# A change to a kernel

A Trainium2 kernel in Tile for eight cores. Each change is traced through the code before it is run; then its result is given, and at the end why.

## The inputs

From the reference program:

~~~python
kernel_name = 'mk_prb_d1_jaxref_r8_cf0fcd'
_drawn_inputs = setup_float32
def setup_float32(seed: int=0):
    np.random.seed(seed)
    _w = jnp.asarray
    def _L0_attn_setup():
        import jax, jax.numpy as jnp
        import numpy as np
        N_HEAD = 16
        NEG_INF = jnp.finfo(jnp.float32).min
        key = jax.random.key(0)
        k1, k2, k3, k4 = jax.random.split(key, 4)
        B, T, C = (4, 256, 128)
        x = jax.random.normal(k1, (B, T, C), dtype=jnp.float32)
        w_attn = jax.random.normal(k2, (C, 3 * C), dtype=jnp.float32) * C ** (-0.5)
        w_proj = jax.random.normal(k3, (C, C), dtype=jnp.float32) * C ** (-0.5)
        decay_raw = jax.random.normal(k4, (N_HEAD,), dtype=jnp.float32)
        return {'x': x, 'w_attn': w_attn, 'w_proj': w_proj, 'decay_raw': decay_raw}
    _L0_attn_in = _L0_attn_setup()
    def _L0_ffn_setup():
        import jax, jax.numpy as jnp
        import numpy as np
        B, T, D = (2, 256, 128)
        E, DFF, TOPK = (8, 512, 2)
        TEMPERATURE = 1.0
        key = jax.random.key(0)
        k_x, k_w1, k_w2, k_r = jax.random.split(key, 4)
        x = jax.random.normal(k_x, (B, T, D), dtype=jnp.float32)
        W1 = jax.random.normal(k_w1, (E, DFF, D), dtype=jnp.float32) * 0.02
        W2 = jax.random.normal(k_w2, (E, D, DFF), dtype=jnp.float32) * 0.02
        Wr = jax.random.normal(k_r, (E, D), dtype=jnp.float32) * 0.02
        return {'x': x, 'W1': W1, 'W2': W2, 'Wr': Wr}
    _L0_ffn_in = _L0_ffn_setup()
    _d = {'L0_attn_x': _L0_attn_in['x'], 'L0_attn_w_attn': _L0_attn_in['w_attn'], 'L0_attn_w_proj': _L0_attn_in['w_proj'], 'L0_attn_decay_raw': _L0_attn_in['decay_raw'], 'L0_ffn_W1': _L0_ffn_in['W1'], 'L0_ffn_W2': _L0_ffn_in['W2'], 'L0_ffn_Wr': _L0_ffn_in['Wr']}
    _x0 = _d['L0_attn_x']
    _d['L0_attn_x'] = jax.random.normal(jax.random.fold_in(jax.random.key(0), 1), (8, 512, 128), dtype=_x0.dtype)
    del _x0
    return _d
def setup_float32(seed=0):
    import zlib
    import numpy as np
    out = dict(_drawn_inputs(seed))
    spreads = {}
    factors = {}
    for name, (base, spread) in spreads.items():
        noise = np.random.default_rng([zlib.crc32(name.encode()), seed]).standard_normal(out[name].shape)
        drawn = base * np.exp(spread * noise) if base else spread * noise
        out[name] = jnp.asarray(drawn.astype(out[name].dtype))
    for name, factor in factors.items():
        out[name] = (out[name] * factor).astype(out[name].dtype)
    return out
def setup_inputs():
    return {k: jnp.asarray(v).astype(jnp.bfloat16) for k, v in setup_float32(0).items()}
~~~

## The kernel

This version passes the check below.

~~~python
import concourse.bass as bass
import concourse.tile as tile
from concourse import mybir
from concourse.libnrt import PhysicalAddress, get_dma_mask_from_physical, logical_to_physical_core_id
from concourse.masks import make_identity
F32 = mybir.dt.float32
BF16 = mybir.dt.bfloat16
ACT = mybir.ActivationFunctionType
ALU = mybir.AluOpType
AX = mybir.AxisListType
GROUP = [list(range(8))]
POOL, DVE, ACTE, PE = mybir.EngineType.Pool, mybir.EngineType.DVE, mybir.EngineType.Activation, mybir.EngineType.PE
CAP = 112
def input_shard_spec():
    all8 = ("core_a", "core_b", "hbm")
    return {
        "L0_attn_x": (all8, None, None),
        "L0_ffn_W1": (all8, None, None),
        "L0_ffn_W2": (all8, None, None),
        "L0_attn_decay_raw": (all8,),
    }
def kernel(tc, ins, outs):
    nc = tc.nc
    x_d, wa_d, wp_d = ins["L0_attn_x"], ins["L0_attn_w_attn"], ins["L0_attn_w_proj"]
    dec_d, w1_d, w2_d, wr_d = ins["L0_attn_decay_raw"], ins["L0_ffn_W1"], ins["L0_ffn_W2"], ins["L0_ffn_Wr"]
    out_d = outs[0]
    SCALE = float(8 ** -0.5)
    with tc.sbuf_pool(name="const", bufs=1) as cp, \
         tc.sbuf_pool(name="work", bufs=3) as wk, \
         tc.psum_pool(name="big", bufs=2) as pbig, \
         tc.psum_pool(name="acc", bufs=2) as pacc, \
         tc.psum_pool(name="yps", bufs=1) as pyp, \
         tc.tile_pool(name="dram", bufs=1, space=bass.MemoryType.DRAM) as dp, \
         tc.manual_schedule(engines={POOL, DVE, ACTE, PE}):
        nc.scalar.preload_act_table_set("natural_log_exp_and_others")
        x = cp.tile([128, 4, 128], BF16, name="x")
        nc.sync.dma_start(out=x[:], in_=x_d[0].rearrange("(p t) d -> p t d", t=4))
        dec = cp.tile([128, 2], BF16, name="dec")
        nc.scalar.dma_start(out=dec[:], in_=dec_d[:].unsqueeze(0).to_broadcast([128, 2]))
        wa = cp.tile([128, 384], BF16, name="wa")
        nc.sync.dma_start(out=wa[:], in_=wa_d[:, :])
        w1 = cp.tile([128, 4, 128], BF16, name="w1")
        nc.sync.dma_start(out=w1[:], in_=w1_d[0].rearrange("(t p) d -> p t d", p=128))
        w2 = cp.tile([128, 512], BF16, name="w2")
        nc.sync.dma_start(out=w2[:], in_=w2_d[0])
        wr = cp.tile([8, 128], BF16, name="wr")
        nc.sync.dma_start(out=wr[:], in_=wr_d[:, :])
        wp = cp.tile([128, 128], BF16, name="wp")
        nc.sync.dma_start(out=wp[:], in_=wp_d[:, :])
        dist = cp.tile([128, 512], F32, name="dist")
        nc.gpsimd.iota(dist[:], pattern=[[1, 512]], base=0, channel_multiplier=-1,
                       allow_small_or_imprecise_dtypes=True)
        ident = cp.tile([128, 128], BF16, name="ident")
        make_identity(nc, ident[:])
        hmask = cp.tile([128, 16], F32, name="hmask")
        nc.gpsimd.memset(hmask[:], 1.0)
        nc.gpsimd.affine_select(out=hmask[:], in_=hmask[:], compare_op=ALU.is_ge, fill=0.0, base=0,
                                pattern=[[-8, 16]], channel_multiplier=1)
        nc.gpsimd.affine_select(out=hmask[:], in_=hmask[:], compare_op=ALU.is_ge, fill=0.0, base=7,
                                pattern=[[8, 16]], channel_multiplier=-1)
        ones = cp.tile([128, 128], BF16, name="ones")
        nc.gpsimd.memset(ones[:], 1.0)
        tri = cp.tile([128, 128], BF16, name="tri")
        nc.gpsimd.affine_select(out=tri[:], in_=ones[:], compare_op=ALU.is_ge, fill=0.0, base=0,
                                pattern=[[1, 128]], channel_multiplier=-1)
        va = cp.tile([128, 4, 16, 9], BF16, name="va")
        nc.gpsimd.memset(va[:], 1.0)
        nc.vector.tensor_scalar(dist[:], dist[:], 0.0, None, op0=ALU.max)
        lg = cp.tile([128, 512], F32, name="lg")
        nc.scalar.activation(lg[:], dist[:], ACT.Ln, bias=1.0)
        sp = cp.tile([128, 2], F32, name="sp")
        sp2 = cp.tile([128, 2], F32, name="sp2")
        sp3 = cp.tile([128, 2], F32, name="sp3")
        dcy = cp.tile([128, 2], F32, name="dcy")
        tmine = [cp.tile([128, 512], BF16, name=f"tmine{j}") for j in range(2)]
        toep = [cp.tile([128, 8, 512], BF16, name=f"toep{j}") for j in range(2)]
        wmine = cp.tile([128, 1024], BF16, name="wmine")
        wall = cp.tile([128, 8, 1024], BF16, name="wall")
        every = cp.tile([128, 8, 512], BF16, name="every")
        st = cp.tile([128, 4, 6], F32, name="st")
        mv = cp.tile([128, 4, 2], F32, name="mv")
        for t in range(4):
            nc.vector.bn_stats(st[:, t, :], x[:, t, :])
        for t in range(4):
            nc.vector.bn_aggr(mv[:, t, :], st[:, t, :])
        ve = cp.tile([128, 4], F32, name="ve")
        nc.vector.tensor_scalar(ve[:], mv[:, :, 1], 1e-5, None, op0=ALU.add)
        nc.vector.scalar_tensor_tensor(sp[:], dec[:], -1.0, dec[:], op0=ALU.mult, op1=ALU.min)
        lnv = cp.tile([128, 4], F32, name="lnv")
        nc.scalar.activation(lnv[:], ve[:], ACT.Ln)
        rstd = cp.tile([128, 4], F32, name="rstd")
        nc.scalar.activation(rstd[:], lnv[:], ACT.Exp, scale=-0.5)
        nc.scalar.activation(sp2[:], sp[:], ACT.Exp)
        nc.scalar.activation(sp3[:], sp2[:], ACT.Ln, bias=1.0)
        xn = cp.tile([128, 4, 128], BF16, name="xn")
        for t in range(4):
            nc.vector.tensor_scalar(xn[:, t, :], x[:, t, :], mv[:, t, 0:1], rstd[:, t:t + 1],
                                    op0=ALU.subtract, op1=ALU.mult)
        nc.vector.scalar_tensor_tensor(dcy[:], dec[:], 0.0, sp3[:], op0=ALU.max, op1=ALU.add)
        def decay_table(j):
            u = wk.tile([128, 512], F32, name="u")
            nc.scalar.activation(u[:], lg[:], ACT.Ln, bias=1.0, scale=dcy[:, j:j + 1])
            nc.scalar.activation(tmine[j][:], u[:], ACT.Exp, scale=-1.0)
            nc.gpsimd.affine_select(out=tmine[j][:, 0:128], in_=tmine[j][:, 0:128],
                                    compare_op=ALU.is_ge, fill=0.0, base=0,
                                    pattern=[[1, 128]], channel_multiplier=-1)
        decay_table(0)
        pt = pacc.tile([128, 1024], BF16, name="acc")
        for f in range(4):
            nc.tensor.transpose(pt[:, f * 128:(f + 1) * 128], w1[:, f, :], ident[:])
        for f in range(4):
            nc.tensor.transpose(pt[:, 512 + f * 128:512 + (f + 1) * 128], w2[:, f * 128:(f + 1) * 128], ident[:])
        pxt = pacc.tile([128, 512], BF16, name="acc")
        for t in range(4):
            nc.tensor.transpose(pxt[:, t * 128:(t + 1) * 128], xn[:, t, :], ident[:])
        xnT = cp.tile([128, 512], BF16, name="xnT")
        nc.vector.tensor_copy(xnT[:].rearrange("d (p t) -> d t p", t=4), pxt[:].rearrange("d (t p) -> d t p", t=4))
        xnT4 = xnT[:].rearrange("d (p t) -> d t p", t=4)
        ps = pbig.tile([128, 2, 512], F32, name="big")
        nc.tensor.matmul(ps[:, 0, :], wa[:, 128:256], xnT[:], start=True, stop=True)
        nc.tensor.matmul(ps[:, 1, :], wa[:, 0:128], xnT[:], start=True, stop=True)
        kT = cp.tile([128, 512], BF16, name="kT")
        nc.vector.tensor_copy(kT[:], ps[:, 0, :])
        qT = cp.tile([128, 512], BF16, name="qT")
        nc.scalar.copy(qT[:], ps[:, 1, :])
        heads = [2 * i + j for j in range(2) for i in range(8)]
        km = {}
        def mask_k(n):
            for h in heads[n:n + 2]:
                km[h] = cp.tile([128, 512], BF16, name=f"km{h}")
                nc.vector.tensor_scalar(km[h][:], kT[:], hmask[:, h:h + 1], None, op0=ALU.mult)
        mask_k(0)
        decay_table(1)
        nc.scalar.copy(wmine[:], pt[:])
        SH = {}
        yp = [pyp.tile([128, 2, 16, 9], F32, name=f"yp{i}") for i in range(2)]
        e_of, p_of = {}, {}
        def score(q, n):
            hs = heads[4 * q:4 * q + 4]
            s = pbig.tile([128, 2, 512], F32, name="big")
            if n < 4:
                for jj in range(2):
                    h = hs[2 * (n // 2) + jj]
                    if n % 2 == 0:
                        nc.tensor.matmul(s[:, jj, :], km[h][:, 0:128], qT[:], start=True, stop=True)
                    else:
                        nc.tensor.matmul(s[:, jj, 0:384], km[h][:, 128:256], qT[:, 128:512], start=True, stop=True)
                        nc.tensor.matmul(s[:, jj, 384:512], km[h][:, 384:512], qT[:, 384:512], start=True, stop=True)
            else:
                for jj in range(4):
                    nc.tensor.matmul(s[:, jj // 2, (jj % 2) * 256:(jj % 2) * 256 + 256], km[hs[jj]][:, 256:384],
                                     qT[:, 256:512], start=True, stop=True)
            e = wk.tile([128, 2, 512], BF16, name="e", bufs=8)
            nc.scalar.activation(e[:], s[:], ACT.Exp, scale=SCALE)
            e_of[q, n] = e
        def weigh(q, n):
            tp = toep[q // 2]
            e = e_of[q, n]
            p = wk.tile([128, 2, 512], BF16, name="p", bufs=12)
            p_of[q, n] = p
            i0 = 4 * (q % 2) + 2 * (n // 2)
            if n == 4:
                i0 = 4 * (q % 2)
                nc.vector.tensor_tensor(p[:].rearrange("p a (b c) -> p (a b) c", b=2), e[:].rearrange("p a (b c) -> p (a b) c", b=2),
                                        tp[:, i0:i0 + 4, 0:256], op=ALU.mult)
            elif n % 2 == 0:
                nc.vector.tensor_tensor(p[:], e[:], tp[:, i0:i0 + 2, :], op=ALU.mult)
            else:
                nc.vector.tensor_tensor(p[:, :, 0:384], e[:, :, 0:384], tp[:, i0:i0 + 2, 0:384], op=ALU.mult)
                nc.vector.tensor_tensor(p[:, :, 384:512], e[:, :, 384:512], tp[:, i0:i0 + 2, 0:128], op=ALU.mult)
        def attend(q, i):
            h = heads[4 * q + i]
            pa, pb, pc = p_of[q, 2 * (i // 2)], p_of[q, 2 * (i // 2) + 1], p_of[q, 4]
            jj = i % 2
            for qt in range(4):
                for ki in range(qt + 1):
                    d = (qt - ki) * 128
                    if ki == 0:
                        lt = pa[:, jj, d:d + 128]
                    elif ki == 1:
                        lt = pb[:, jj, d:d + 128]
                    elif ki == 2:
                        lt = pc[:, i // 2, (i % 2) * 256 + d:(i % 2) * 256 + d + 128]
                    else:
                        lt = pb[:, jj, 384:512]
                    nc.tensor.matmul(yp[qt // 2][:, qt % 2, h, :], lt, va[:, ki, h, :], start=(ki == 0), stop=(ki == qt))
        def v_proj():
            pv = pacc.tile([128, 4, 128], F32, name="acc")
            for t in range(4):
                nc.tensor.matmul(pv[:, t, :], xnT[:, t * 128:(t + 1) * 128], wa[:, 256:384], start=True, stop=True)
            nc.vector.tensor_copy(va[:, :, :, 0:8], pv[:].rearrange("p t (h d) -> p t h d", h=16))
        iot = cp.tile([128, 8, CAP], BF16, name="iot")
        iop = cp.tile([128, 1], F32, name="iop")
        lgt = cp.tile([128, 4, 8], F32, name="lgt")
        mk = cp.tile([128, 4, 8], BF16, name="mk")
        gate = cp.tile([128, 4, 8], BF16, name="gate")
        posm = cp.tile([128, 4, 8], BF16, name="posm")
        G = [cp.tile([128, 8, CAP], BF16, name=f"G{t}") for t in range(4)]
        GT = cp.tile([128, 4, 8, 128], BF16, name="GT")
        posb = cp.tile([128, 4, 8, 128], BF16, name="posb")
        xg = [cp.tile([128, 8, CAP], BF16, name=f"xg{q}") for q in range(2)]
        gsl = cp.tile([128, 2, 8], F32, name="gsl")
        pos_d = dp.tile([32, 128], BF16, name="pos_d")
        def route_logits():
            pw = pacc.tile([128, 8], BF16, name="acc")
            nc.tensor.transpose(pw[:], wr[:], ident[0:8, 0:8])
            wrT = cp.tile([128, 8], BF16, name="wrT")
            nc.vector.tensor_copy(wrT[:], pw[:])
            plg = pacc.tile([128, 4, 8], F32, name="acc")
            for t in range(4):
                nc.tensor.matmul(plg[:, t, :], xnT4[:, t, :], wrT[:], start=True, stop=True)
            nc.vector.tensor_copy(lgt[:], plg[:])
        def route_top2():
            m8 = cp.tile([128, 4, 8], F32, name="m8")
            for t in range(4):
                nc.vector.max(m8[:, t, :], lgt[:, t, :])
            el = cp.tile([128, 4, 8], F32, name="el")
            nc.vector.tensor_tensor(mk[:], lgt[:], m8[:, :, 1:2].to_broadcast([128, 4, 8]), op=ALU.is_ge)
            nc.vector.tensor_tensor(el[:], lgt[:], m8[:, :, 0:1].to_broadcast([128, 4, 8]), op=ALU.subtract)
            SH["el"] = el
        def route_pos():
            pp = pacc.tile([128, 2, 2, 8], F32, name="acc")
            nc.tensor.matmul(pp[:].rearrange("p q t e -> p (q t e)"), tri[:], mk[:].rearrange("p t e -> p (t e)"), start=True, stop=False)
            nc.tensor.matmul(pp[:, :, 1, :], ones[:], mk[:].rearrange("p (q t) e -> p q t e", q=2)[:, :, 0, :], start=False, stop=True)
            nc.vector.tensor_tensor(posm[:], pp[:].rearrange("p q t e -> p (q t) e"), mk[:], op=ALU.mult)
            ptp = pacc.tile([32, 128], BF16, name="acc")
            nc.tensor.transpose(ptp[:], posm[:].rearrange("p t e -> p (t e)"), ident[:])
            pst = cp.tile([32, 128], BF16, name="pst")
            nc.vector.tensor_copy(pst[:], ptp[:])
            nc.sync.dma_start(out=pos_d[:], in_=pst[:])
            nc.sync.dma_start(out=posb[0:CAP].rearrange("p t e k -> p (t e k)"),
                              in_=pos_d[:].rearrange("a b -> (a b)").unsqueeze(0).to_broadcast([CAP, 4096]))
        def route_gate():
            el = SH["el"]
            ee = cp.tile([128, 4, 8], F32, name="ee")
            nc.scalar.activation(ee[:], el[:], ACT.Exp)
            nc.vector.tensor_tensor(ee[:], ee[:], mk[:], op=ALU.mult)
            gs = cp.tile([128, 4], F32, name="gs")
            nc.vector.reduce_sum(gs[:], ee[:], axis=AX.X)
            gr = cp.tile([128, 4], F32, name="gr")
            nc.vector.reciprocal(gr[:], gs[:])
            nc.vector.tensor_tensor(gate[:], ee[:], gr[:].unsqueeze(2).to_broadcast([128, 4, 8]), op=ALU.mult)
        def make_g(t):
            nc.vector.tensor_tensor(G[t][:], iot[:], posm[:, t, :].unsqueeze(2).to_broadcast([128, 8, CAP]), op=ALU.is_equal)
        def make_gt(t):
            nc.vector.tensor_scalar(GT[0:CAP, t], posb[0:CAP, t], iop[0:CAP, 0:1], None, op0=ALU.is_equal)
        def gather(q, half):
            pg = pacc.tile([128, 4, CAP], F32, name="acc")
            for k in range(2):
                t = 2 * q + k
                nc.tensor.matmul(pg[:], xn[:, t, :], G[t][:, 4 * half:4 * half + 4, :], start=(k == 0), stop=(k == 1))
            nc.vector.tensor_copy(xg[q][:, 4 * half:4 * half + 4, :], pg[:])
        def slot_gates():
            pgs = pacc.tile([CAP, 2, 8], F32, name="acc")
            for q in range(2):
                for e in range(8):
                    for k in range(2):
                        t = 2 * q + k
                        nc.tensor.matmul(pgs[:, q, e:e + 1], G[t][:, e, :], gate[:, t, e:e + 1], start=(k == 0), stop=(k == 1))
            nc.vector.tensor_copy(gsl[0:CAP], pgs[:])
        steps = [(q, n) for q in range(4) for n in range(5)]
        between = {
            0: [lambda: mask_k(2), v_proj, route_logits, route_top2],
            1: [route_pos, route_gate, lambda: weigh(0, 0)],
            2: [lambda: mask_k(4)], 3: [lambda: mask_k(6)], 6: [lambda: mask_k(8)], 8: [lambda: mask_k(10)],
            10: [lambda: gather(0, 0)], 11: [lambda: mask_k(12), lambda: gather(0, 1)], 13: [lambda: mask_k(14)],
            14: [lambda: gather(1, 0)], 15: [lambda: gather(1, 1)], 16: [lambda: make_gt(0), slot_gates],
            17: [lambda: make_gt(1)], 18: [lambda: make_gt(2)], 19: [lambda: make_gt(3)],
        }
        weighed = {0: [], 1: []}
        LAGW, todo_w = 2, []
        with tc.collective(replica_groups=GROUP, shared_outs=[toep[0][:], toep[1][:], wall[:]], sems=3) as cc:
            inc = [cc.remote_dma_broadcast_einops(toep[j][:], tmine[j][:], remote_sem=cc.sems[j], repeat="R p f -> S p R f") for j in range(2)]
            inc.append(cc.remote_dma_broadcast_einops(wall[:], wmine[:], remote_sem=cc.sems[2], repeat="R p f -> S p R f"))
            nc.gpsimd.iota(iot[:], pattern=[[0, 8], [1, CAP]], base=1, channel_multiplier=0, allow_small_or_imprecise_dtypes=True)
            nc.gpsimd.iota(iop[:], pattern=[[0, 1]], base=1, channel_multiplier=1, allow_small_or_imprecise_dtypes=True)
            nc.gpsimd.memset(every[:], 0.0)
            cc.wait_inc(cc.sems[0], inc[0], acquire=[toep[0][:]])
            done = set([(0, 0)])
            for i, (q, n) in enumerate(steps):
                score(q, n)
                for f in between.get(i, []):
                    f()
                if i == 1:
                    make_g(0)
                    make_g(1)
                    cc.wait_inc(cc.sems[1], inc[1], acquire=[toep[1][:]])
                    make_g(2)
                    make_g(3)
                    cc.wait_inc(cc.sems[2], inc[2], acquire=[wall[:]])
                if i >= 1:
                    a = steps[i - 1]
                    if a not in done:
                        weigh(*a)
                        done.add(a)
                if i >= 6 and (i - 6) % 5 < 4:
                    attend((i - 6) // 5, (i - 6) % 5)
            weigh(3, 4)
        units = [(q, i) for q in range(2) for i in range(4)]
        h_of, y_of = {}, {}
        def up(u):
            q, i = units[u]
            ph = pbig.tile([128, 2, 512], F32, name="big")
            for k in range(2):
                e = 2 * i + k
                for f in range(4):
                    nc.tensor.matmul(ph[:, k, f * CAP:(f + 1) * CAP], wall[:, e, f * 128:(f + 1) * 128], xg[q][:, e, :], start=True, stop=True)
            ht = wk.tile([128, 2, 4 * CAP], BF16, name="ht")
            nc.scalar.activation(ht[:], ph[:, :, 0:4 * CAP], ACT.Silu)
            h_of[u] = ht
        def down(u):
            q, i = units[u]
            py = pacc.tile([128, 2, 128], F32, name="acc")
            for k in range(2):
                e = 2 * i + k
                for f in range(4):
                    nc.tensor.matmul(py[0:CAP, k, :], h_of[u][:, k, f * CAP:(f + 1) * CAP],
                                     wall[:, e, 512 + f * 128:512 + (f + 1) * 128], start=(f == 0), stop=(f == 3))
            ys = wk.tile([128, 2, 128], BF16, name="ys")
            nc.vector.tensor_tensor(ys[0:CAP], py[0:CAP], gsl[0:CAP, q, 2 * i:2 * i + 2].unsqueeze(2).to_broadcast([CAP, 2, 128]), op=ALU.mult)
            y_of[u] = ys
        up(0)
        for i in range(4):
            attend(3, i)
        up(1)
        yn = cp.tile([128, 4, 16, 8], BF16, name="yn")
        rl = cp.tile([128, 4, 16], F32, name="rl")
        for i in range(2):
            nc.vector.reciprocal(rl[:, 2 * i:2 * i + 2, :], yp[i][:, :, :, 8])
            for k in range(2):
                t = 2 * i + k
                nc.vector.tensor_tensor(yn[:, t], yp[i][:, k, :, 0:8], rl[:, t, :].unsqueeze(2).to_broadcast([128, 16, 8]), op=ALU.mult)
        down(0)
        pyt = pacc.tile([128, 512], BF16, name="acc")
        for t in range(4):
            nc.tensor.transpose(pyt[:, t * 128:(t + 1) * 128], yn[:, t].rearrange("p h d -> p (h d)"), ident[:])
        ynT = cp.tile([128, 512], BF16, name="ynT")
        nc.vector.tensor_copy(ynT[:], pyt[:])
        pf = pyp.tile([128, 4, 128], F32, name="yp0")
        nc.tensor.matmul(pf[:].rearrange("p t d -> p (t d)"), ident[:], x[:].rearrange("p t d -> p (t d)"), start=True, stop=False, skip_group_check=True)
        up(2)
        down(1)
        for t in range(4):
            nc.tensor.matmul(pf[:, t, :], ynT[:].rearrange("c (p t) -> c t p", t=4)[:, t, :], wp[:], start=False, stop=False, skip_group_check=True)
        def combine(u):
            q, i = units[u]
            for k in range(2):
                e = 2 * i + k
                for t in (2 * q, 2 * q + 1):
                    nc.tensor.matmul(pf[:, t, :], GT[0:CAP, t, e, :], y_of[u][0:CAP, k, :], start=False, stop=(e == 7), skip_group_check=True)
        combine(0)
        for u in range(2, 8):
            if u + 1 < 8:
                up(u + 1)
            down(u)
            combine(u - 1)
        combine(7)
        omine = cp.tile([128, 4, 128], BF16, name="omine")
        nc.vector.tensor_copy(omine[:], pf[:])
        with tc.collective(replica_groups=GROUP, shared_outs=[every[:]], sems=1) as cc:
            for arm in tc.SwitchCoreId([mybir.EngineType.Pool]):
                rank = arm.logical % 8
                base = arm.logical - rank
                phys = [logical_to_physical_core_id(base % 128 + r, arm.node_id_4 & 1, trn_type="TRN2") for r in range(8)]
                masks = [get_dma_mask_from_physical(phys[r], phys[0]) for r in range(8)]
                if rank:
                    to = PhysicalAddress.from_phys(phys[0])
                    cc.remote_dma(every[:, rank, :], omine[:].rearrange("p t d -> p (t d)"), remote_sem=cc.sems[0],
                                  pid=to.pnc, routing_id=to.rid, dma_engine_mask=masks[rank])
                else:
                    cc.wait_entry_barrier(synchronizes=[every[:]])
                    cc.wait_inc(cc.sems[0], sum(bin(m).count("1") for m in masks[1:]), acquire=[every[:, 1:, :]])
        nc.scalar.dma_start(out=out_d[0].rearrange("(p t) d -> p (t d)", t=4), in_=omine[:].rearrange("p t d -> p (t d)"))
        nc.sync.dma_start(out=out_d[1:8].rearrange("b (p t) d -> p b (t d)", t=4), in_=every[:, 1:, :])
~~~

## The check

Each version is built for the chip and then run in the instruction-level simulator with its race detector on. The run must end, and the outputs must be finite and agree with the reference within bounds. A version can fail by a data race, a semaphore race, a deadlock, NaN or inf, wrong values, a read of memory that it has not written, or a refusal by the build. The simulator fills memory that was never written with NaN and refuses most reads of bytes that still belong to an earlier tile. Tile gives a tile its slot at its first write; tiles of one tag take their slots in the order in which the code first writes them, while other ready work may be reordered; a deadlock over slots is found when the kernel is built.

## Change 1, to the kernel above

~~~diff
--- before.py
+++ after.py
@@ -1,3 +1,4 @@
+from contextlib import ExitStack
 import concourse.bass as bass
 import concourse.tile as tile
 from concourse import mybir
@@ -47,6 +48,14 @@
         nc.sync.dma_start(out=wr[:], in_=wr_d[:, :])
         wp = cp.tile([128, 128], BF16, name="wp")
         nc.sync.dma_start(out=wp[:], in_=wp_d[:, :])
+        zero = cp.tile([128, 512], BF16, name="zero")
+        nc.gpsimd.memset(zero[:], 0.0)
+        ypt = [pyp.tile([128, 512], F32, name=f"yp{i}") for i in range(2)]
+        yp = [y[:, 0:288].rearrange("p (a h d) -> p a h d", a=2, h=16) for y in ypt]
+        def warm(n):
+            for _ in range(n):
+                nc.tensor.matmul(ypt[1][:, 288:512], zero[:, 0:128], zero[:, 0:224], start=True, stop=True)
+        warm(16)
         dist = cp.tile([128, 512], F32, name="dist")
         nc.gpsimd.iota(dist[:], pattern=[[1, 512]], base=0, channel_multiplier=-1,
                        allow_small_or_imprecise_dtypes=True)
@@ -65,6 +74,10 @@
                                 pattern=[[1, 128]], channel_multiplier=-1)
         va = cp.tile([128, 4, 16, 9], BF16, name="va")
         nc.gpsimd.memset(va[:], 1.0)
+        iot = cp.tile([128, 8, CAP], BF16, name="iot")
+        nc.gpsimd.iota(iot[:], pattern=[[0, 8], [1, CAP]], base=1, channel_multiplier=0, allow_small_or_imprecise_dtypes=True)
+        iop = cp.tile([128, 1], F32, name="iop")
+        nc.gpsimd.iota(iop[:], pattern=[[0, 1]], base=1, channel_multiplier=1, allow_small_or_imprecise_dtypes=True)
         nc.vector.tensor_scalar(dist[:], dist[:], 0.0, None, op0=ALU.max)
         lg = cp.tile([128, 512], F32, name="lg")
         nc.scalar.activation(lg[:], dist[:], ACT.Ln, bias=1.0)
@@ -79,20 +92,22 @@
         every = cp.tile([128, 8, 512], BF16, name="every")
         st = cp.tile([128, 4, 6], F32, name="st")
         mv = cp.tile([128, 4, 2], F32, name="mv")
-        for t in range(4):
-            nc.vector.bn_stats(st[:, t, :], x[:, t, :])
-        for t in range(4):
-            nc.vector.bn_aggr(mv[:, t, :], st[:, t, :])
         ve = cp.tile([128, 4], F32, name="ve")
-        nc.vector.tensor_scalar(ve[:], mv[:, :, 1], 1e-5, None, op0=ALU.add)
+        lnv = cp.tile([128, 4], F32, name="lnv")
+        rstd = cp.tile([128, 4], F32, name="rstd")
+        xn = cp.tile([128, 4, 128], BF16, name="xn")
+        for i in range(2):
+            for t in (2 * i, 2 * i + 1):
+                nc.vector.bn_stats(st[:, t, :], x[:, t, :])
+            for t in (2 * i, 2 * i + 1):
+                nc.vector.bn_aggr(mv[:, t, :], st[:, t, :])
+            hs = slice(2 * i, 2 * i + 2)
+            nc.vector.tensor_scalar(ve[:, hs], mv[:, hs, 1], 1e-5, None, op0=ALU.add)
+            nc.scalar.activation(lnv[:, hs], ve[:, hs], ACT.Ln)
+            nc.scalar.activation(rstd[:, hs], lnv[:, hs], ACT.Exp, scale=-0.5)
         nc.vector.scalar_tensor_tensor(sp[:], dec[:], -1.0, dec[:], op0=ALU.mult, op1=ALU.min)
-        lnv = cp.tile([128, 4], F32, name="lnv")
-        nc.scalar.activation(lnv[:], ve[:], ACT.Ln)
-        rstd = cp.tile([128, 4], F32, name="rstd")
-        nc.scalar.activation(rstd[:], lnv[:], ACT.Exp, scale=-0.5)
         nc.scalar.activation(sp2[:], sp[:], ACT.Exp)
         nc.scalar.activation(sp3[:], sp2[:], ACT.Ln, bias=1.0)
-        xn = cp.tile([128, 4, 128], BF16, name="xn")
         for t in range(4):
             nc.vector.tensor_scalar(xn[:, t, :], x[:, t, :], mv[:, t, 0:1], rstd[:, t:t + 1],
                                     op0=ALU.subtract, op1=ALU.mult)
@@ -104,36 +119,57 @@
             nc.gpsimd.affine_select(out=tmine[j][:, 0:128], in_=tmine[j][:, 0:128],
                                     compare_op=ALU.is_ge, fill=0.0, base=0,
                                     pattern=[[1, 128]], channel_multiplier=-1)
+        comm = ExitStack()
+        cc = comm.enter_context(tc.collective(replica_groups=GROUP, shared_outs=[toep[0][:], toep[1][:], wall[:]], sems=3))
+        inc = []
+        def share(dst, src):
+            inc.append(cc.remote_dma_broadcast_einops(dst[:], src[:], remote_sem=cc.sems[len(inc)], repeat="R p f -> S p R f"))
         decay_table(0)
+        share(toep[0], tmine[0])
+        decay_table(1)
+        share(toep[1], tmine[1])
         pt = pacc.tile([128, 1024], BF16, name="acc")
         for f in range(4):
             nc.tensor.transpose(pt[:, f * 128:(f + 1) * 128], w1[:, f, :], ident[:])
         for f in range(4):
             nc.tensor.transpose(pt[:, 512 + f * 128:512 + (f + 1) * 128], w2[:, f * 128:(f + 1) * 128], ident[:])
+        wrT = cp.tile([128, 8], BF16, name="wrT")
+        pw = pbig.tile([128, 8], BF16, name="big")
+        nc.tensor.transpose(pw[:], wr[:], ident[0:8, 0:8])
+        nc.scalar.copy(wrT[:], pw[:])
+        warm(6)
         pxt = pacc.tile([128, 512], BF16, name="acc")
         for t in range(4):
             nc.tensor.transpose(pxt[:, t * 128:(t + 1) * 128], xn[:, t, :], ident[:])
         xnT = cp.tile([128, 512], BF16, name="xnT")
         nc.vector.tensor_copy(xnT[:].rearrange("d (p t) -> d t p", t=4), pxt[:].rearrange("d (t p) -> d t p", t=4))
         xnT4 = xnT[:].rearrange("d (p t) -> d t p", t=4)
-        ps = pbig.tile([128, 2, 512], F32, name="big")
-        nc.tensor.matmul(ps[:, 0, :], wa[:, 128:256], xnT[:], start=True, stop=True)
-        nc.tensor.matmul(ps[:, 1, :], wa[:, 0:128], xnT[:], start=True, stop=True)
+        warm(4)
+        psk = pbig.tile([128, 512], F32, name="big")
+        psq = pbig.tile([128, 512], F32, name="big")
+        nc.tensor.matmul(psk[:], wa[:, 128:256], xnT[:], start=True, stop=True)
+        nc.tensor.matmul(psq[:], wa[:, 0:128], xnT[:], start=True, stop=True)
         kT = cp.tile([128, 512], BF16, name="kT")
-        nc.vector.tensor_copy(kT[:], ps[:, 0, :])
+        nc.vector.tensor_copy(kT[:], psk[:])
         qT = cp.tile([128, 512], BF16, name="qT")
-        nc.scalar.copy(qT[:], ps[:, 1, :])
+        nc.scalar.copy(qT[:], psq[:])
+        lgt = cp.tile([128, 4, 8], F32, name="lgt")
+        plg = pacc.tile([128, 4, 8], F32, name="acc")
+        for t in range(4):
+            nc.tensor.matmul(plg[:, t, :], xnT4[:, t, :], wrT[:], start=True, stop=True)
+        nc.scalar.copy(lgt[:], plg[:])
+        nc.scalar.copy(wmine[:], pt[:])
+        share(wall, wmine)
+        nc.gpsimd.memset(every[:], 0.0)
+        warm(4)
         heads = [2 * i + j for j in range(2) for i in range(8)]
         km = {}
-        def mask_k(n):
-            for h in heads[n:n + 2]:
+        def mask_k(n, m=1):
+            for h in heads[n:n + m]:
                 km[h] = cp.tile([128, 512], BF16, name=f"km{h}")
                 nc.vector.tensor_scalar(km[h][:], kT[:], hmask[:, h:h + 1], None, op0=ALU.mult)
-        mask_k(0)
-        decay_table(1)
-        nc.scalar.copy(wmine[:], pt[:])
+        mask_k(0, 2)
         SH = {}
-        yp = [pyp.tile([128, 2, 16, 9], F32, name=f"yp{i}") for i in range(2)]
         e_of, p_of = {}, {}
         def score(q, n):
             hs = heads[4 * q:4 * q + 4]
@@ -150,10 +186,11 @@
                 for jj in range(4):
                     nc.tensor.matmul(s[:, jj // 2, (jj % 2) * 256:(jj % 2) * 256 + 256], km[hs[jj]][:, 256:384],
                                      qT[:, 256:512], start=True, stop=True)
-            e = wk.tile([128, 2, 512], BF16, name="e", bufs=8)
+            e = wk.tile([128, 2, 512], BF16, name="e", bufs=12)
             nc.scalar.activation(e[:], s[:], ACT.Exp, scale=SCALE)
             e_of[q, n] = e
-        def weigh(q, n):
+        def weigh(q, n, eng=None):
+            eng = eng or (nc.gpsimd if (q, n) in on_pool else nc.vector)
             tp = toep[q // 2]
             e = e_of[q, n]
             p = wk.tile([128, 2, 512], BF16, name="p", bufs=12)
@@ -161,13 +198,13 @@
             i0 = 4 * (q % 2) + 2 * (n // 2)
             if n == 4:
                 i0 = 4 * (q % 2)
-                nc.vector.tensor_tensor(p[:].rearrange("p a (b c) -> p (a b) c", b=2), e[:].rearrange("p a (b c) -> p (a b) c", b=2),
+                eng.tensor_tensor(p[:].rearrange("p a (b c) -> p (a b) c", b=2), e[:].rearrange("p a (b c) -> p (a b) c", b=2),
                                         tp[:, i0:i0 + 4, 0:256], op=ALU.mult)
             elif n % 2 == 0:
-                nc.vector.tensor_tensor(p[:], e[:], tp[:, i0:i0 + 2, :], op=ALU.mult)
+                eng.tensor_tensor(p[:], e[:], tp[:, i0:i0 + 2, :], op=ALU.mult)
             else:
-                nc.vector.tensor_tensor(p[:, :, 0:384], e[:, :, 0:384], tp[:, i0:i0 + 2, 0:384], op=ALU.mult)
-                nc.vector.tensor_tensor(p[:, :, 384:512], e[:, :, 384:512], tp[:, i0:i0 + 2, 0:128], op=ALU.mult)
+                eng.tensor_tensor(p[:, :, 0:384], e[:, :, 0:384], tp[:, i0:i0 + 2, 0:384], op=ALU.mult)
+                eng.tensor_tensor(p[:, :, 384:512], e[:, :, 384:512], tp[:, i0:i0 + 2, 0:128], op=ALU.mult)
         def attend(q, i):
             h = heads[4 * q + i]
             pa, pb, pc = p_of[q, 2 * (i // 2)], p_of[q, 2 * (i // 2) + 1], p_of[q, 4]
@@ -189,9 +226,6 @@
             for t in range(4):
                 nc.tensor.matmul(pv[:, t, :], xnT[:, t * 128:(t + 1) * 128], wa[:, 256:384], start=True, stop=True)
             nc.vector.tensor_copy(va[:, :, :, 0:8], pv[:].rearrange("p t (h d) -> p t h d", h=16))
-        iot = cp.tile([128, 8, CAP], BF16, name="iot")
-        iop = cp.tile([128, 1], F32, name="iop")
-        lgt = cp.tile([128, 4, 8], F32, name="lgt")
         mk = cp.tile([128, 4, 8], BF16, name="mk")
         gate = cp.tile([128, 4, 8], BF16, name="gate")
         posm = cp.tile([128, 4, 8], BF16, name="posm")
@@ -201,15 +235,6 @@
         xg = [cp.tile([128, 8, CAP], BF16, name=f"xg{q}") for q in range(2)]
         gsl = cp.tile([128, 2, 8], F32, name="gsl")
         pos_d = dp.tile([32, 128], BF16, name="pos_d")
-        def route_logits():
-            pw = pacc.tile([128, 8], BF16, name="acc")
-            nc.tensor.transpose(pw[:], wr[:], ident[0:8, 0:8])
-            wrT = cp.tile([128, 8], BF16, name="wrT")
-            nc.vector.tensor_copy(wrT[:], pw[:])
-            plg = pacc.tile([128, 4, 8], F32, name="acc")
-            for t in range(4):
-                nc.tensor.matmul(plg[:, t, :], xnT4[:, t, :], wrT[:], start=True, stop=True)
-            nc.vector.tensor_copy(lgt[:], plg[:])
         def route_top2():
             m8 = cp.tile([128, 4, 8], F32, name="m8")
             for t in range(4):
@@ -240,8 +265,11 @@
             gr = cp.tile([128, 4], F32, name="gr")
             nc.vector.reciprocal(gr[:], gs[:])
             nc.vector.tensor_tensor(gate[:], ee[:], gr[:].unsqueeze(2).to_broadcast([128, 4, 8]), op=ALU.mult)
+        pose = [cp.tile([128, 8, CAP], BF16, name=f"pose{t}") for t in range(4)]
+        def spread(t):
+            nc.gpsimd.tensor_copy(pose[t][:], posm[:, t, :].unsqueeze(2).to_broadcast([128, 8, CAP]))
         def make_g(t):
-            nc.vector.tensor_tensor(G[t][:], iot[:], posm[:, t, :].unsqueeze(2).to_broadcast([128, 8, CAP]), op=ALU.is_equal)
+            nc.vector.tensor_tensor(G[t][:], iot[:], pose[t][:], op=ALU.is_equal)
         def make_gt(t):
             nc.vector.tensor_scalar(GT[0:CAP, t], posb[0:CAP, t], iop[0:CAP, 0:1], None, op0=ALU.is_equal)
         def gather(q, half):
@@ -259,43 +287,39 @@
                         nc.tensor.matmul(pgs[:, q, e:e + 1], G[t][:, e, :], gate[:, t, e:e + 1], start=(k == 0), stop=(k == 1))
             nc.vector.tensor_copy(gsl[0:CAP], pgs[:])
         steps = [(q, n) for q in range(4) for n in range(5)]
-        between = {
-            0: [lambda: mask_k(2), v_proj, route_logits, route_top2],
-            1: [route_pos, route_gate, lambda: weigh(0, 0)],
-            2: [lambda: mask_k(4)], 3: [lambda: mask_k(6)], 6: [lambda: mask_k(8)], 8: [lambda: mask_k(10)],
-            10: [lambda: gather(0, 0)], 11: [lambda: mask_k(12), lambda: gather(0, 1)], 13: [lambda: mask_k(14)],
-            14: [lambda: gather(1, 0)], 15: [lambda: gather(1, 1)], 16: [lambda: make_gt(0), slot_gates],
-            17: [lambda: make_gt(1)], 18: [lambda: make_gt(2)], 19: [lambda: make_gt(3)],
+        on_pool = {(1, 0), (1, 2), (2, 0), (2, 2), (3, 0)}
+        M = lambda n: (lambda: mask_k(n))
+        W = lambda q, n: (lambda: weigh(q, n))
+        plan = {
+            0: [M(2), M(3), v_proj, route_top2, M(4), route_pos, M(5), M(6)],
+            1: [M(7), route_gate, W(0, 0), lambda: [spread(t) for t in range(4)]],
+            2: [W(0, 1)],
+            3: [W(0, 2), lambda: make_g(0)],
+            4: [W(0, 3), lambda: make_g(1), M(8)],
+            5: [W(0, 4), M(9), lambda: make_g(2)],
+            6: [W(1, 0), lambda: cc.wait_inc(cc.sems[1], inc[1], acquire=[toep[1][:]]), M(10), lambda: make_g(3)],
+            7: [W(1, 1), M(11)],
+            8: [W(1, 2), M(12)],
+            9: [W(1, 3), M(13)],
+            10: [W(1, 4), M(14), lambda: gather(0, 0)],
+            11: [W(2, 0), M(15), lambda: gather(0, 1)],
+            12: [W(2, 1)],
+            13: [W(2, 2), lambda: cc.wait_inc(cc.sems[2], inc[2], acquire=[wall[:]])],
+            14: [W(2, 3), lambda: gather(1, 0)],
+            15: [W(2, 4), lambda: gather(1, 1)],
+            16: [W(3, 0)],
+            17: [W(3, 1), slot_gates],
+            18: [W(3, 2)],
+            19: [W(3, 3), W(3, 4)],
         }
-        weighed = {0: [], 1: []}
-        LAGW, todo_w = 2, []
-        with tc.collective(replica_groups=GROUP, shared_outs=[toep[0][:], toep[1][:], wall[:]], sems=3) as cc:
-            inc = [cc.remote_dma_broadcast_einops(toep[j][:], tmine[j][:], remote_sem=cc.sems[j], repeat="R p f -> S p R f") for j in range(2)]
-            inc.append(cc.remote_dma_broadcast_einops(wall[:], wmine[:], remote_sem=cc.sems[2], repeat="R p f -> S p R f"))
-            nc.gpsimd.iota(iot[:], pattern=[[0, 8], [1, CAP]], base=1, channel_multiplier=0, allow_small_or_imprecise_dtypes=True)
-            nc.gpsimd.iota(iop[:], pattern=[[0, 1]], base=1, channel_multiplier=1, allow_small_or_imprecise_dtypes=True)
-            nc.gpsimd.memset(every[:], 0.0)
-            cc.wait_inc(cc.sems[0], inc[0], acquire=[toep[0][:]])
-            done = set([(0, 0)])
-            for i, (q, n) in enumerate(steps):
-                score(q, n)
-                for f in between.get(i, []):
-                    f()
-                if i == 1:
-                    make_g(0)
-                    make_g(1)
-                    cc.wait_inc(cc.sems[1], inc[1], acquire=[toep[1][:]])
-                    make_g(2)
-                    make_g(3)
-                    cc.wait_inc(cc.sems[2], inc[2], acquire=[wall[:]])
-                if i >= 1:
-                    a = steps[i - 1]
-                    if a not in done:
-                        weigh(*a)
-                        done.add(a)
-                if i >= 6 and (i - 6) % 5 < 4:
-                    attend((i - 6) // 5, (i - 6) % 5)
-            weigh(3, 4)
+        cc.wait_inc(cc.sems[0], inc[0], acquire=[toep[0][:]])
+        for i, (q, n) in enumerate(steps):
+            score(q, n)
+            for f in plan.get(i, []):
+                f()
+            if i >= 7 and (i - 7) % 5 < 4:
+                attend((i - 7) // 5, (i - 7) % 5)
+        comm.close()
         units = [(q, i) for q in range(2) for i in range(4)]
         h_of, y_of = {}, {}
         def up(u):
@@ -320,9 +344,12 @@
             nc.vector.tensor_tensor(ys[0:CAP], py[0:CAP], gsl[0:CAP, q, 2 * i:2 * i + 2].unsqueeze(2).to_broadcast([CAP, 2, 128]), op=ALU.mult)
             y_of[u] = ys
         up(0)
+        attend(2, 3)
         for i in range(4):
             attend(3, i)
         up(1)
+        for t in range(2):
+            make_gt(t)
         yn = cp.tile([128, 4, 16, 8], BF16, name="yn")
         rl = cp.tile([128, 4, 16], F32, name="rl")
         for i in range(2):
@@ -349,6 +376,8 @@
                 for t in (2 * q, 2 * q + 1):
                     nc.tensor.matmul(pf[:, t, :], GT[0:CAP, t, e, :], y_of[u][0:CAP, k, :], start=False, stop=(e == 7), skip_group_check=True)
         combine(0)
+        for t in range(2, 4):
+            make_gt(t)
         for u in range(2, 8):
             if u + 1 < 8:
                 up(u + 1)
~~~

### Trace

1. Hunks in order.
 - `ExitStack` import.
 - New `zero` (1 KiB SBUF). `ypt` replaces `yp`: two one-bank PSUM tiles, tags `yp0`/`yp1`, with `yp` as views of columns 0:288. `warm` writes `ypt[1]` columns 288:512.
 - `iot`, `iop` are filled early on Pool.
 - Statistics run in two halves through `ve`, `lnv`, `rstd`.
 - The first collective opens early. `share` issues the broadcasts on sems 0, 1, 2. `decay_table(1)` moves up.
 - `pw` moves to tag `big`; `ps` splits into `psk` and `psq`; `plg` (tag `acc`) is written before `pt` is copied out.
 - unused Tag `e` gets 12 slots. Some `weigh` calls move to Pool.
 - New `pose` tiles and `spread` on Pool; `make_g` reads `pose`.
 - `between` becomes `plan`; waits on sems 1 and 2 move to steps 6 and 13; `attend` lags by 7; `attend(2, 3)` and `make_gt` move to the tail.

2. PSUM capacity. `big` is 2 slots of 4 KiB, 4 banks; `acc` 2 banks; `yp0` and `yp1` one each: 8 of 8. `ypt` is 512 fp32, exactly 2048 bytes, so the count is unchanged.

3. `warm` and accumulation bits. Does `start=True` in `ypt[1]`'s bank erase a partial sum? The Trainium skill's PSUM page says such a matmul clears the whole bank's bits on the quadrants written. Calls are `warm(16)`, `warm(6)`, `warm(4)`, `warm(4)`, all before the first `score`; the first `attend` is at i=7. PE is manually scheduled, and the TensorE page says matmuls start and finish in program order. Within `attend`, each (qt, h) group runs ki=0..qt back to back, so a later `start` only clears bits of finished groups. Columns 288:512 have no reader. `zero` is memset before `warm(16)`; stationary [128,128] by moving 224 gives [128,224], ending at byte 2048. No partial sum is lost.

4. The views. 288 = 2·16·9, so `yp[qt // 2][:, qt % 2, h, :]` addresses the former columns. Column 8 still holds the denominator. `pf` reuses tag `yp0` after `yn` has read it.

5. Slots of `big`. First writes: `pw`, `psk`, `psq`, then scores. `psq` needs a free slot: that of `pw`, freed by `nc.scalar.copy(wrT[:], pw[:])`, or that of `psk`, freed by the `kT` copy. On ACT that copy follows both decay tables, which need `lg` and `dcy`, neither dependent on `psq`. The first score takes a slot when `kT` or `qT` has been copied; it reads both anyway.

6. Slots of `acc`. Could this deadlock? `pt` takes one, `pxt` the other, and `plg` comes third, while `nc.scalar.copy(wmine[:], pt[:])` stands after `nc.scalar.copy(lgt[:], plg[:])` on ACT. If `plg` had to take `pt`'s slot, the cycle would close. Slots are taken from a pool of free ones at first write, though, and `pxt` is freed by the `xnT` copy on DVE, which `plg` already needs through `xnT4`. So `plg` lands in `pxt`'s slot; the `lgt` copy runs, then `wmine`, and `pv` finds a slot. This holds given free-pool allocation; strict rotation would hang here.

7. Statistics halves. i=0 writes `mv[:, 0:2]`, `ve`, `lnv`, `rstd` columns 0:2; i=1 writes 2:4. `xn` for t=0..3 reads after both halves. `sp` is written on DVE before ACT's `sp2`. Every column has its writer.

8. Collective. `cc.sems[len(inc)]` is evaluated before the append: 0, 1, 2. `toep[0]` goes after `tmine[0]`'s table, `toep[1]` after the second, `wall` after `wmine`. All three sends precede the first `cc.wait_inc`, so no core waits for a send a peer has put behind its own wait. Plan lambdas resolve `cc` during the loop, before the later collective rebinds it. `comm.close()` comes after the wait on sem 2 at step 13. How `wait_inc` picks its engine is not shown.

9. Acquire order. `weigh(q, n)` reads `toep[q // 2]`. Steps 1–10 weigh q=0,1 on `toep[0]`, acquired before the loop; `W(2, 0)` at 11 follows the `toep[1]` wait at 6. `up(0)`, the first reader of `wall`, follows the wait at 13.

10. Heads. `score(0, 2)` at 2 wants 2, 3: masked at 0. `score(1, 0)` at 5 wants 4, 5, and `score(1, 2)` at 7 wants 6, 7: masked at 0 and 1. `score(2, 0)` at 10 wants 8, 9: 4 and 5. `score(2, 2)` at 12 wants 10, 11: 6 and 7. `score(3, 0)` at 15 wants 12, 13: 8 and 9. `score(3, 2)` at 17 wants 14, 15: 10 and 11. No `km` key is missing.

11. Attends and `p`. `attend(0, 0)` at 7 reads p(0,4), weighed at 5; `attend(1, 0)` at 12 reads p(1,4), weighed at 10; `attend(2, 0)` at 17 reads p(2,4), weighed at 15. i=17..19 give (2,0)..(2,2), and the tail adds `attend(2, 3)` and all of q=3. The thirteenth `p`, (2,2) at 13, needs one release; `attend(0, 3)` at 10 has made five. The eighteenth, (3,2) at 18, uses p(1,0) or p(1,1), freed by `attend(1, 1)` at 13. The twentieth is covered by `attend(1, 3)` at 15. `e` with 12 slots is consumed one step after it is made.

12. Pool work. `on_pool` holds only n=0 and n=2, so all operands are SBUF bf16 [128,2,512]; no PSUM touches Pool. `spread` copies `posm` (SBUF) broadcast into `pose`. The GPSIMD page warns that consecutive Pool instructions do not synchronise different cores; here each reads its own partitions, and the inputs come from DVE, ACT or DMA. Cycle check: `spread` at 1 waits for `posm` from step 0; DVE's `make_g(0)` at 3 waits for `spread`. Pool's `weigh(1, 0)` at 6 waits for the Exp of `score(1, 0)`, whose masks are early. No loop forms.

13. Routing. `lgt` now comes from ACT before `route_top2`; `wrT` precedes `plg`. `route_pos` at 0 follows `mk`; `route_gate` at 1 reads `SH["el"]`. `G[0]`..`G[3]` are made at 3, 4, 5, 6; gathers are at 10, 11, 14, 15; `slot_gates` is at 17.

14. `GT`. t=0, 1 are built before `combine(0)`, which uses q=0. t=2, 3 are built after `combine(0)` and before `combine(4)`, the first with q=1. `posb` comes from the unchanged DMA pair.

15. SBUF. New: `pose` 7168, four more `e` slots 8192, `zero` 1024 bytes. The listed tiles come to about 175 KiB against roughly 208 KiB usable, so room remains.

16. Weighing. No certain fault appears. The riskiest new access is `plg` taking an `acc` slot while `pt` is still unread; the `xnT` copy, which frees `pxt`, closes it under free-slot allocation. The remaining doubt is the earlier opening of the collective, whose internals are not printed. The forecast is that the check should pass.

Verdict before the run: it passes the check (chance of passing: 82 in 100).

### Result

The version passed the check.

## Why change 1 passed

A near version read memory that it had not written, or went out of bounds:

~~~text
concourse.bass_interp.WorkerFailure: Worker process crashed during simulation: 1 (exit code 1), 2 (exit code 1), 4 (exit code 1), 5 (exit code 1), 6 (exit code 1), 7 (exit code 1), 8 (exit code 1)
Worker 1 raised RuntimeError: Attempt to read data for psum tensor yp0_264 (id: 8) accessed memory that's potentially conflicting with
- yp0_130 (line 53, id: 1)
(The other workers' errors are in this exception's `raised`, and on stderr.)
~~~

From that version to this one:

~~~diff
--- before.py
+++ after.py
@@ -51,9 +51,10 @@
         zero = cp.tile([128, 512], BF16, name="zero")
         nc.gpsimd.memset(zero[:], 0.0)
-        pz = pyp.tile([128, 512], F32, name="yp0")
+        ypt = [pyp.tile([128, 512], F32, name=f"yp{i}") for i in range(2)]
+        yp = [y[:, 0:288].rearrange("p (a h d) -> p a h d", a=2, h=16) for y in ypt]
         def warm(n):
             for _ in range(n):
-                nc.tensor.matmul(pz[:], zero[:, 0:128], zero[:], start=True, stop=True)
-        warm(8)
+                nc.tensor.matmul(ypt[1][:, 288:512], zero[:, 0:128], zero[:, 0:224], start=True, stop=True)
+        warm(16)
         dist = cp.tile([128, 512], F32, name="dist")
         nc.gpsimd.iota(dist[:], pattern=[[1, 512]], base=0, channel_multiplier=-1,
@@ -137,5 +138,5 @@
         nc.tensor.transpose(pw[:], wr[:], ident[0:8, 0:8])
         nc.scalar.copy(wrT[:], pw[:])
-        warm(3)
+        warm(6)
         pxt = pacc.tile([128, 512], BF16, name="acc")
         for t in range(4):
@@ -144,5 +145,5 @@
         nc.vector.tensor_copy(xnT[:].rearrange("d (p t) -> d t p", t=4), pxt[:].rearrange("d (t p) -> d t p", t=4))
         xnT4 = xnT[:].rearrange("d (p t) -> d t p", t=4)
-        warm(2)
+        warm(4)
         psk = pbig.tile([128, 512], F32, name="big")
         psq = pbig.tile([128, 512], F32, name="big")
@@ -161,5 +162,5 @@
         share(wall, wmine)
         nc.gpsimd.memset(every[:], 0.0)
-        warm(2)
+        warm(4)
         heads = [2 * i + j for j in range(2) for i in range(8)]
         km = {}
@@ -170,5 +171,4 @@
         mask_k(0, 2)
         SH = {}
-        yp = [pyp.tile([128, 2, 16, 9], F32, name=f"yp{i}") for i in range(2)]
         e_of, p_of = {}, {}
         def score(q, n):
@@ -345,4 +345,5 @@
             y_of[u] = ys
         up(0)
+        attend(2, 3)
         for i in range(4):
             attend(3, i)
~~~

The change could most easily have broken at the new lag. With `if i >= 7 and (i - 7) % 5 < 4:` over 20 steps, i = 17, 18, 19 attend (2,0), (2,1), (2,2); (2,3) would fall at i = 20, which does not exist. The old lag of 6 reached it at i = 19. The tail line `attend(2, 3)` restores it. `heads[11]` is 7, so that call alone writes head 7 in both `yp` tiles, which `nc.vector.reciprocal(rl[:, 2 * i:2 * i + 2, :], yp[i][:, :, :, 8])` reads for all 16 heads.

The near version lacks that line. Its `pz` took the `yp0` slot and `warm` wrote the whole bank; a later `yp0` tile, with bufs=1, took the same slot. Head 7's columns, not rewritten, still belonged to `pz`. That fits the message's read of `yp0_264` against `yp0_130 (line 53, id: 1)`, the `pz` line. The later tile is `yp[0]`: the only other later tile of that tag, `pf`, is written in full before its read. The rule, that most reads of bytes still owned by an earlier tile are refused, comes from the check, and the message shows it for this read. Here `warm` writes only columns 288:512 of `ypt[1]`, clear of the 288 columns of `yp`. A version with the new `ypt` but without the tail call was not run.

On a chip. No chip run of this version is shown, and a pass in the simulator leaves that open.

The trace in hindsight. The forecast was right. Step 11 decided it, by counting "i=17..19 give (2,0)..(2,2), and the tail adds `attend(2, 3)`"; it did not name head 7 or the read that needs it, and step 16 ranked another access as riskiest. Step 11 is false in "consumed one step after it is made": `W(3, 4)` stands at step 19, the same step as `score(3, 4)`. Step 6 rested on slot allocation by free slot, and step 8 left open how `wait_inc` picks its engine. The pass settles that the `acc` order builds without a deadlock. The settled facts close the other: `wait_inc` by default runs nothing and holds no engine.

To carry over. When the lag of a software-pipelined loop grows, list which trips fall off its end, and check that the tail writes every accumulator column that a later whole-tile read takes.
